# A change to a kernel

A Trainium2 kernel in Tile. Each change is traced through the code before it is run; then its result is given, and at the end why.

## The inputs

The reference program's inputs, by name, type and shape:

~~~text
x: float32 [32, 128, 512]
cond_1024: float32 [32, 512]
L0_cond_ln_g: float32 [512]
L0_cond_ln_b: float32 [512]
L0_cond_Wg: float32 [512, 512]
L0_cond_bg: float32 [512]
L0_cond_Wb: float32 [512, 512]
L0_cond_bb: float32 [512]
L0_cond_Wqkv: float32 [1536, 512]
L0_cond_bqkv: float32 [1536]
L0_cond_Wp: float32 [512, 512]
L0_cond_bp: float32 [512]
L0_cond_W1: float32 [2048, 512]
L0_cond_b1: float32 [2048]
L0_cond_W2: float32 [512, 2048]
L0_cond_b2: float32 [512]
L1_cond_norm1_w: float32 [512]
L1_cond_film1_w: float32 [512, 1024]
L1_cond_film1_b: float32 [1024]
L1_cond_q_w: float32 [512, 512]
L1_cond_q_b: float32 [512]
L1_cond_k_w: float32 [512, 512]
L1_cond_k_b: float32 [512]
L1_cond_v_w: float32 [512, 512]
L1_cond_v_b: float32 [512]
L1_cond_proj_w: float32 [512, 512]
L1_cond_proj_b: float32 [512]
L1_cond_norm2_w: float32 [512]
L1_cond_film2_w: float32 [512, 1024]
L1_cond_film2_b: float32 [1024]
L1_cond_mlp_w1: float32 [512, 2048]
L1_cond_mlp_b1: float32 [2048]
L1_cond_mlp_w2: float32 [2048, 512]
L1_cond_mlp_b2: float32 [512]
~~~

## The kernel

This version passes the check below.

~~~python
from contextlib import ExitStack
import concourse.bass as bass
import concourse.tile as tile
from concourse import mybir
from concourse.bass import ts
from concourse.masks import make_identity
from concourse._compat import with_exitstack
FP = mybir.dt.float32
FR = mybir.dt.float32r
AF = mybir.ActivationFunctionType
ALU = mybir.AluOpType
AX = mybir.AxisListType
B, N, D = 32, 128, 512
P = 128
KC = D // P
HEADS, HD = 16, 32
F = 4 * D
FC = F // P
G = 4
NG = B // G
EPS_LN = 1e-5
EPS_RMS = 1e-6
ISD = float(D) ** -0.5
C_BQ0, C_BK0, C_BV0, C_BK1, C_BV1, C_B1 = range(0, 24, 4)
NCOLS = C_B1 + FC
(R_BG, R_LNG, R_LNB, R_BB, R_SC1, R_SH1, R_N1, R_SC2, R_SH2, R_N2,
 R_BP0, R_BP1, R_B2, R_BQ1) = range(14)
PARTS = ((0, 0), (0, 1), (1, 0))
@with_exitstack
def cond_seq_kernel(ctx: ExitStack, tc, x, condT, wcond, w0, w1, wk1, wm1, wm2, cols, rows, out):
    nc = tc.nc
    ctx.enter_context(nc.allow_non_contiguous_dma(reason="broadcast rows"))
    const = ctx.enter_context(tc.tile_pool(name="const", bufs=1))
    big = ctx.enter_context(tc.tile_pool(name="big", bufs=19))
    dp = ctx.enter_context(tc.tile_pool(name="dp", bufs=6))
    pp = ctx.enter_context(tc.tile_pool(name="pp", bufs=8))
    lp = ctx.enter_context(tc.tile_pool(name="lp", bufs=7))
    sm = ctx.enter_context(tc.tile_pool(name="sm", bufs=4))
    dram = ctx.enter_context(tc.tile_pool(name="dram", bufs=1, space=bass.MemoryType.DRAM))
    ps_mm = ctx.enter_context(tc.tile_pool(name="ps_mm", bufs=2, space=bass.MemoryType.PSUM))
    ps_s = ctx.enter_context(tc.tile_pool(name="ps_s", bufs=2, space=bass.MemoryType.PSUM))
    ps_e = ctx.enter_context(tc.tile_pool(name="ps_e", bufs=4, space=bass.MemoryType.PSUM))
    def mm_tile(name):
        return ps_mm.tile([P, D], FP, tag="mm", name=name)
    def s_tile(name):
        return ps_s.tile([P, D], FP, tag="s", name=name)
    def e_bank(name):
        return ps_e.tile([P, D], FP, tag="e", name=name)
    def w_tile(name, dt=FR, shape=(P, KC, D)):
        return big.tile(list(shape), dt, tag="w", name=name)
    def d_tile(name, dt=FR, shape=(P, 2, D)):
        return dp.tile(list(shape), dt, tag="d", name=name)
    def p_tile(name, dt=FP, shape=(P, D)):
        return pp.tile(list(shape), dt, tag="p", name=name)
    def l_tile(name):
        return lp.tile([P, D], FP, tag="l", name=name)
    def r_tile(name):
        return const.tile([P, D], FP, tag="row", bufs=3, name=name)
    def chunks(t, n=KC):
        return t.rearrange("p (c f) -> p c f", c=n)
    def load(t, src, by=None):
        (by or nc.sync).dma_start(out=t, in_=src)
        return t
    def row_of(r, n=P, make=p_tile):
        t = make(f"row{r}")
        load(t[:n], rows[r].partition_broadcast(n))
        return t
    ident = const.tile([P, P], FP, name="ident")
    make_identity(nc, ident)
    nc.scalar.preload_act_table_set("natural_log_exp_and_others")
    neghalf = const.tile([P, 1], FP, name="neghalf")
    nc.gpsimd.memset(neghalf, -0.5)
    ones = const.tile([P, P], FP, name="ones")
    nc.gpsimd.memset(ones, 1.0)
    col = load(const.tile([P, NCOLS], FP, name="col"), cols)
    cT = load(const.tile([P, KC, B], FP, name="cT"), condT)
    pick = const.tile([P, G, P], FR, name="pick")
    rootd = const.tile([P, HD], FP, name="rootd")
    nc.vector.memset(rootd, float(D) ** 0.5)
    nmx = [const.tile([P, 4, 32], FP, name=f"nmx{j}") for j in range(2)]
    for t in nmx:
        nc.gpsimd.memset(t, 0.0)
    def split_sb(pair, sl, src, eng=None):
        hi, lo = (t[sl] for t in pair)
        nc.vector.tensor_copy(hi, src)
        (eng or nc.gpsimd).tensor_tensor(lo, src, hi.bitcast(FP), ALU.subtract)
    def split_ps(pair, sl, ps):
        hi, lo = (t[sl] for t in pair)
        nc.scalar.copy(hi, ps)
        nc.vector.tensor_tensor(lo, ps, hi.bitcast(FP), ALU.subtract)
    def w_pair(name):
        return w_tile(f"{name}h"), w_tile(f"{name}l")
    def d_pair(name):
        t = d_tile(name)
        return t[:, 0], t[:, 1]
    def load_split(name, src):
        pair = w_pair(name)
        for k in range(KC):
            st = load(p_tile(f"{name}s{k}"), src[:, k])
            split_sb(pair, (slice(None), k), st, nc.vector if k % 2 else nc.gpsimd)
        return pair
    def split_w(pair, raw, k, eng):
        hi, lo = (t[:, k] for t in pair)
        nc.scalar.copy(hi, raw[:, k])
        eng.tensor_tensor(lo, raw[:, k], hi.bitcast(FP), ALU.subtract)
    def sub(pair, *sl):
        return tuple(t[(slice(None), *sl)] for t in pair)
    def mm3(make, terms, done=None):
        calls = [(a[pa], b[pb]) for a, b in terms for pa, pb in PARTS]
        n = len(calls)
        st = {}
        def call(j):
            if j == 0:
                st["ps"] = make()
            nc.tensor.matmul(st["ps"], *calls[j], start=(j == 0), stop=(j == n - 1))
            if j == n - 1 and done:
                done(st["ps"])
        return [lambda j=j: call(j) for j in range(n)]
    def blocks(stream, n):
        def block(j):
            for call in stream[j : j + n]:
                call()
        return [lambda j=j: block(j) for j in range(0, len(stream), n)]
    def run(*streams):
        order = sorted(
            ((j + 0.5) / len(s), i, j) for i, s in enumerate(streams) for j in range(len(s))
        )
        for _, i, j in order:
            streams[i][j]()
    mod = [dram.tile([B, 2, D], FP, name=f"mod{j}") for j in range(3)]
    def cond_l0(wc, rows4, sel4):
        ps, psg = mm_tile("psc"), mm_tile("pscg")
        for q in (0, 96):
            nc.tensor.matmul(ps[q : q + B], sel4[:, q : q + 32], rows4, start=True, stop=False)
        nc.tensor.matmul(psg[:64], sel4[:, 32:96], rows4, start=True, stop=True)
        lng, lnb, a, b = (p_tile(f"c{nm}")[:B] for nm in ("lng", "lnb", "a", "b"))
        nc.scalar.copy(lng, psg[:B])
        nc.scalar.copy(lnb, psg[32 : 32 + B])
        yield
        for k in range(KC):
            for j, q in enumerate((0, 96)):
                nc.tensor.matmul(
                    ps[q : q + B], cT[:, k, :], wc[k // 2][:, 2 * j + k % 2],
                    start=False, stop=(k == KC - 1),
                )
        nc.scalar.copy(b, ps[96 : 96 + B])
        pairs = d_tile("cs")
        def parts(j, t):
            nc.sync.dma_start(out=mod[0][:, j], in_=t)
            nc.vector.tensor_copy(pairs[:B, j], t)
            nc.vector.tensor_tensor(
                pairs[32 : 32 + B, j], t, pairs[:B, j].bitcast(FP), ALU.subtract
            )
        nc.vector.tensor_tensor(a, ps[:B], lng, ALU.mult)
        parts(0, a)
        yield [pairs[: 2 * B, 0]]
        nc.vector.tensor_tensor(lnb, ps[:B], lnb, ALU.mult)
        nc.vector.tensor_tensor(b, b, lnb, ALU.add)
        parts(1, b)
        yield [pairs[: 2 * B, 1]]
    def cond_w(j):
        return load(w_tile(f"wc{j}", FP), wcond[:, j])
    def cond_layer(i, r_sc, r_sh, r_n):
        ws = [cond_w(2 + 2 * i + j) for j in range(2)]
        a = p_tile(f"ca{i}")
        for j, r in enumerate((r_sc, r_sh)):
            load(a[32 * j : 32 * j + 32], rows[r].partition_broadcast(32))
        n = row_of(r_n, B)[:B]
        def work():
            ps = mm_tile(f"psc{i}")
            for k in range(KC):
                for j in range(2):
                    nc.tensor.matmul(
                        ps[32 * j : 32 * j + 32], cT[:, k, :], ws[j][:, k],
                        start=(k == 0), stop=(k == KC - 1),
                    )
            nc.vector.tensor_tensor(a[: 2 * B], ps[: 2 * B], a[: 2 * B], ALU.add)
            nc.vector.scalar_tensor_tensor(a[:B], a[:B], 1.0, n, ALU.add, ALU.mult)
            for j in range(2):
                nc.sync.dma_start(out=mod[1 + i][:, j], in_=a[32 * j : 32 * j + 32])
        return work
    def mod_rows(layer, b):
        t = d_tile(f"mod{layer}_{b}", FP)
        load(
            t.rearrange("p a d -> p (a d)"),
            mod[layer][b].rearrange("a d -> (a d)").partition_broadcast(P),
        )
        return t[:, 0], t[:, 1]
    xs = [[x[ts(b, P), :] for b in range(B)]]
    for n in range(2):
        xs.append([dram.tile([P, D], FP, name=f"xs{n}_{b}") for b in range(B)])
    def load_x(layer, b, tag="x"):
        return load(l_tile(f"{tag}{layer}_{b}"), xs[layer][b])
    def stats_of(name, t, kind):
        st = sm.tile([P, 6], FP, tag="st", name=f"st{name}")
        nc.vector.bn_stats(st, t)
        mv = sm.tile([P, 2], FP, tag="mv", name=f"mv{name}")
        nc.vector.bn_aggr(mv, st)
        v = sm.tile([P, 1], FP, tag="v", name=f"v{name}")
        if kind == "ln":
            nc.vector.tensor_scalar(v, mv[:, 1:2], EPS_LN, None, ALU.add)
        else:
            nc.vector.scalar_tensor_tensor(
                v, mv[:, 0:1], mv[:, 0:1], mv[:, 1:2], ALU.mult, ALU.add
            )
            nc.vector.tensor_scalar(v, v, EPS_RMS, None, ALU.add)
        r = sm.tile([P, 1], FP, tag="r", name=f"r{name}")
        nc.gpsimd.tensor_tensor(r, v, neghalf, ALU.pow)
        return mv[:, 0:1], r
    hs = {}
    def spread(name, parts, b, sel):
        ps = mm_tile(name)
        nc.tensor.matmul(ps, sel[:, b], parts, start=True, stop=True)
        return ps
    class Prep:
        def __init__(self, layer, b, X=None, modulation=None):
            self.layer, self.b, self.name = layer, b, f"n{layer}_{b}"
            self.X = load_x(layer, b) if X is None else X
            self.sc, self.sh = modulation or mod_rows(layer, b)
            if layer == 1 and b % G == 0:
                us1[b // G] = sm.tile([P, G], FP, tag="us", name=f"us{self.name}")
        def stats(self):
            self.m, self.r = stats_of(self.name, self.X, "rms" if self.layer else "ln")
        def first(self):
            self.stats()
            self.scaled()
        def scaled(self):
            m = self.m
            self.h = p_tile(f"h{self.name}")
            if self.layer == 0:
                nc.vector.scalar_tensor_tensor(
                    self.h, self.X, m, self.sc, ALU.subtract, ALU.mult
                )
        def second(self):
            h, r = self.h, self.r
            if self.layer == 0:
                nc.vector.scalar_tensor_tensor(h, h, r, self.sh, ALU.mult, ALU.add)
                return
            nc.vector.scalar_tensor_tensor(h, self.X, r, self.sc, ALU.mult, ALU.mult)
            if self.layer == 2:
                nc.vector.tensor_tensor(h, h, self.sh, ALU.add)
                return
            nc.gpsimd.tensor_tensor(h, h, self.sh, ALU.add)
        def third(self):
            if self.layer != 1:
                return
            g, i = divmod(self.b, G)
            nc.vector.scalar_tensor_tensor(
                self.X, self.h, 1.0, wu, ALU.mult, ALU.mult, accum_out=us1[g][:, i : i + 1]
            )
        def rest(self):
            g, i = divmod(self.b, G)
            if i == 0:
                hs[self.layer, g] = (
                    w_pair(self.name),
                    w_tile(f"{self.name}f", FP) if self.layer == 1 else None,
                )
            pair, full = hs[self.layer, g]
            ps = s_tile(f"pst{self.name}")
            for c in range(KC):
                nc.tensor.transpose(ps[:, ts(c, P)], self.h[:, ts(c, P)], ident)
            sl = (slice(None), slice(None), ts(i, P))
            if self.layer == 1:
                hi, lo = (t[sl] for t in pair)
                nc.scalar.copy(full[sl], chunks(ps))
                nc.scalar.copy(hi, chunks(ps))
                nc.gpsimd.tensor_tensor(lo, full[sl], hi.bitcast(FP), ALU.subtract)
            else:
                split_ps(pair, sl, chunks(ps))
    us1 = {}
    def prep(*a):
        p = Prep(*a)
        p.first()
        p.second()
        p.third()
        return p.rest
    row0 = r_tile("row0")
    wu = r_tile("wu")
    row1 = r_tile("row1")
    W0 = {}
    qk, vs, es, os_, mT = {}, {}, {}, {}, {}
    def weighted(name, w, o):
        acc = p_tile(name)
        nc.vector.tensor_scalar(acc, w[0], col[:, o : o + 1], None, ALU.mult)
        for k in range(1, KC):
            nc.vector.scalar_tensor_tensor(
                acc, w[k], col[:, o + k : o + k + 1], acc, ALU.mult, ALU.add
            )
        return acc
    def over_rows(name, acc):
        ps = mm_tile(name)
        nc.tensor.matmul(ps, ones, acc, start=True, stop=True)
        return ps
    def l0_row(got):
        acc, bp = got
        nc.vector.scalar_tensor_tensor(
            row0, over_rows("psrow0", acc), ISD, bp, ALU.mult, ALU.add
        )
    def values0(b):
        g, i = divmod(b, G)
        hT = hs[0, g][0]
        def done(ps):
            if i == 0:
                vs[g] = w_tile(f"v{g}", FP)
            nc.scalar.copy(vs[g][:, i], ps)
        return mm3(
            lambda: mm_tile(f"psv{b}"),
            [(sub(hT, k, ts(i, P)), sub(W0["v"], k)) for k in range(KC)],
            done,
        )
    def qk0(s):
        g, c = divmod(s, KC)
        hT = hs[0, g][0]
        qk[s] = d_tile(f"qk{s}", FP)
        streams = []
        for a, (nm, bias) in enumerate((("q", C_BQ0), ("k", C_BK0))):
            def done(ps, a=a, bias=bias):
                nc.scalar.activation(
                    qk[s][:, a], ps, AF.Identity, bias=col[:, bias + c : bias + c + 1], scale=1.0
                )
            streams.append(mm3(
                lambda nm=nm: mm_tile(f"ps{nm}{s}"),
                [(sub(W0[nm], k, ts(c, P)), sub(hT, k)) for k in range(KC)],
                done,
            ))
        return streams
    def energies(s):
        banks = [e_bank(f"pse{s}_{r}") for r in range(4)]
        q, k = qk[s][:, 0], qk[s][:, 1]
        def call(i, r):
            nc.tensor.matmul(
                banks[r][:, ts(i, P)],
                q[32 * r : 32 * r + 32, ts(i, P)],
                k[32 * r : 32 * r + 32, ts(i, P)],
                start=True, stop=True,
            )
        run([lambda i=i, r=r: call(i, r) for i in range(G) for r in range(4)])
        t = nmx[s % 2]
        nm = sm.tile([P, 4, G], FP, tag="nm", name=f"nm{s}")
        for r in range(4):
            nc.vector.tensor_reduce(nm[:, r], chunks(banks[r]), AX.X, ALU.max, negate=True)
        nc.vector.tensor_copy(t[:, :, :G].bitcast(FR), nm)
        nc.vector.tensor_tensor(t[:, :, G : 2 * G], nm, t[:, :, :G], ALU.subtract)
    def maxima(s):
        ps = e_bank(f"psm{s}")[:, :P]
        nc.tensor.transpose(ps, nmx[s % 2].rearrange("p r j -> p (r j)"), ident)
        mT[s] = sm.tile([P, P], FR, tag="mT", name=f"mT{s}", bufs=2)
        nc.scalar.copy(mT[s], ps)
    def exponentials(s):
        banks = [e_bank(f"pst{s}_{r}") for r in range(4)]
        q, k = qk[s][:, 0], qk[s][:, 1]
        for i in range(G):
            for r in range(4):
                rr = slice(32 * r, 32 * r + 32)
                nc.tensor.matmul(
                    banks[r][:, ts(i, P)], pick[rr, i], mT[s][rr], start=True, stop=False
                )
            for r in range(4):
                rr = slice(32 * r, 32 * r + 32)
                nc.tensor.matmul(
                    banks[r][:, ts(i, P)], k[rr, ts(i, P)], q[rr, ts(i, P)],
                    start=False, stop=True,
                )
        es[s] = []
        for r in range(4):
            e = p_tile(f"e{s}_{r}")
            nc.scalar.activation(e, banks[r], AF.Exp)
            es[s].append(e)
    def heads_out(s):
        g, c = divmod(s, KC)
        e, v = es.pop(s), vs[g]
        if c == 0:
            os_[g] = w_pair(f"o{g}")
        pso, pss = s_tile(f"pso{s}"), s_tile(f"pss{s}")
        for i in range(G):
            for r in range(4):
                rr = slice(32 * r, 32 * r + 32)
                nc.tensor.matmul(
                    pso[rr, ts(i, P)], v[:, i, 32 * (4 * c + r) : 32 * (4 * c + r) + 32],
                    e[r][:, ts(i, P)], start=True, stop=True,
                )
        for r in range(4):
            nc.tensor.matmul(
                pss[32 * r : 32 * r + 32], rootd, e[r], start=True, stop=True
            )
        w = p_tile(f"rs{s}")
        nc.scalar.activation(w, pss, AF.Ln)
        nc.scalar.activation(w, w, AF.Exp, scale=-1.0)
        nc.vector.tensor_tensor(pss, pss, w, ALU.mult)
        nc.vector.tensor_tensor(w, pso, w, ALU.mult)
        nc.vector.scalar_tensor_tensor(w, pss, 2.0, w, ALU.subtract, ALU.mult, reverse0=True)
        hi, lo = (t[:, c] for t in os_[g])
        nc.scalar.copy(hi, w)
        nc.gpsimd.tensor_tensor(lo, w, hi.bitcast(FP), ALU.subtract)
    class End:
        def __init__(self, b):
            self.b = b
            self.X = load_x(0, b, "xe")
            self.sc, self.sh = mod_rows(0, b)
        def bias(self):
            nc.gpsimd.tensor_tensor(self.X, self.X, row0, ALU.add)
        def stream(self):
            g, i = divmod(self.b, G)
            def done(ps):
                self.ps = ps
            return mm3(
                lambda: mm_tile(f"psp{self.b}"),
                [(sub(os_[g], k, ts(i, P)), sub(W0["p"], k)) for k in range(KC)],
                done,
            )
        def add(self):
            nc.vector.tensor_tensor(self.X, self.ps, self.X, ALU.add)
        def first(self):
            X = self.X
            m, self.r = stats_of(f"e{self.b}", X, "ln")
            self.t = p_tile(f"te{self.b}")
            nc.vector.scalar_tensor_tensor(self.t, X, m, self.sc, ALU.subtract, ALU.mult)
            nc.gpsimd.tensor_tensor(X, X, self.sh, ALU.add)
        def second(self):
            X = self.X
            nc.vector.scalar_tensor_tensor(X, self.t, self.r, X, ALU.mult, ALU.add)
            nc.sync.dma_start(out=xs[1][self.b], in_=X)
    cq = const.tile([P, KC], FP, name="cq")
    W1 = {}
    def l1_wu(acc):
        nc.scalar.copy(wu, over_rows("pswu", acc))
    w1d = [dram.tile([P, KC, D], FP, name=f"w1dm{q}") for q in "hl"]
    def l1_m(a, bb):
        banks = [e_bank(f"psm{c}") for c in range(KC)]
        def call(k, c):
            nc.tensor.matmul(
                banks[c], a[k][:, ts(c, P)], bb[k], start=(k == 0), stop=(k == KC - 1)
            )
        def done(c):
            pair = d_pair(f"w1m{c}")
            split_ps(pair, (slice(None),), banks[c])
            for t, q in zip(pair, w1d):
                nc.sync.dma_start(out=q[:, c], in_=t.bitcast(FP))
        return [lambda k=k, c=c: call(k, c) for k in range(KC) for c in range(KC)], done
    def l1_load():
        W1["m"] = w_pair("w1m")
        for t, q in zip(W1["m"], w1d):
            load(t.bitcast(FP), q)
    def l1_vp(a, bb, c):
        if c == 0:
            W1["vp"] = w_pair("w1vp")
        ps = mm_tile(f"psvp{c}")
        for k in range(KC):
            nc.tensor.matmul(ps, a[:, k], bb[k], start=(k == 0), stop=(k == KC - 1))
        split_ps(W1["vp"], (slice(None), c), ps)
    def l1_cq(c):
        w, bq = load(p_tile(f"wk{c}"), wk1[:, c]), row_of(R_BQ1)
        def work():
            nc.vector.scalar_tensor_tensor(
                w, w, 1.0, bq, ALU.mult, ALU.mult, accum_out=cq[:, c : c + 1]
            )
        return work
    def l1_row(got):
        acc, bp = got
        nc.vector.tensor_tensor(row1, over_rows("psrow1", acc), bp, ALU.add)
    Ts, V1, S1 = {}, {}, {}
    def keys1(g):
        hT = hs[1, g][0]
        Ts[g] = w_tile(f"T{g}", FP)
        calls = []
        for c in range(KC):
            def done(ps, c=c):
                nc.scalar.activation(
                    Ts[g][:, c], ps, AF.Identity, bias=cq[:, c : c + 1], scale=1.0
                )
            calls.append(mm3(
                lambda c=c: (e_bank if g or c else mm_tile)(f"psT{g}_{c}"),
                [(sub(W1["m"], k, ts(c, P)), sub(hT, k)) for k in range(KC)],
                done,
            ))
        return calls
    def values1(g):
        hT = hs[1, g][0]
        calls = []
        for i in range(G):
            def done(ps, i=i):
                if i % 2 == 0:
                    V1[g, "t"] = w_tile(f"V{g}_{i}", FR, (P, 2, 2, D))
                t = V1[g, "t"]
                V1[g, i] = t[:, i % 2, 0], t[:, i % 2, 1]
                split_ps(V1[g, i], (slice(None),), ps)
            calls.append(mm3(
                lambda i=i: mm_tile(f"psV{g}_{i}"),
                [(sub(hT, k, ts(i, P)), sub(W1["vp"], k)) for k in range(KC)],
                done,
            ))
        return calls
    def scores1(g):
        full = hs[1, g][1]
        ps = e_bank(f"pss{g}")
        S1[g] = ps
        def call(i, c):
            nc.tensor.matmul(
                ps[:, ts(i, P)], Ts[g][:, c, ts(i, P)], full[:, c, ts(i, P)],
                start=(c == 0), stop=(c == KC - 1),
            )
        return [lambda i=i, c=c: call(i, c) for i in range(G) for c in range(KC)]
    def softmax1(g):
        ps, us = S1[g], us1[g]
        nm = sm.tile([P, G], FP, tag="nm", name=f"nm1_{g}")
        nc.vector.tensor_reduce(nm, chunks(ps), AX.X, ALU.max)
        nc.vector.tensor_tensor(nm, nm, us, ALU.add)
        nc.vector.tensor_tensor(nm, us, nm, ALU.subtract)
        nc.vector.tensor_scalar(nm, nm, ISD, None, ALU.mult)
        total = sm.tile([P, G], FP, tag="total", name=f"total1_{g}")
        e = p_tile(f"e1_{g}")
        for i in range(G):
            nc.scalar.activation(
                e[:, ts(i, P)], ps[:, ts(i, P)], AF.Exp,
                bias=nm[:, i : i + 1], scale=ISD, accum_out=total[:, i : i + 1],
            )
        S1[g] = e, total
    def divided1(g):
        e, total = S1[g]
        inv = sm.tile([P, G], FP, tag="inv", name=f"inv1_{g}")
        nc.vector.reciprocal(inv, total)
        nc.vector.tensor_tensor(
            chunks(e), chunks(e), inv[:, :, None].to_broadcast([P, G, P]), ALU.mult
        )
        S1[g] = e
    def turn1(g):
        e = S1[g]
        pst = s_tile(f"psaT{g}")
        for i in range(G):
            nc.tensor.transpose(pst[:, ts(i, P)], e[:, ts(i, P)], ident)
        aT = d_pair(f"aT{g}")
        split_ps(aT, (slice(None),), pst)
        S1[g] = aT
    class Out:
        def __init__(self, b):
            self.b = b
            self.X = load_x(1, b, "xe")
        def bias(self):
            nc.gpsimd.tensor_tensor(self.X, self.X, row1, ALU.add)
        def stream(self):
            X = self.X
            g, i = divmod(self.b, G)
            def done(ps):
                nc.vector.tensor_tensor(X, ps, X, ALU.add)
                nc.sync.dma_start(out=xs[2][self.b], in_=X)
            return mm3(
                lambda: e_bank(f"pso1_{self.b}"), [(sub(S1[g], ts(i, P)), V1[g, i])], done
            )
    wa, wb = {}, {}
    def layer2(g):
        hT = hs[2, g][0]
        def hidden(f):
            ps = mm_tile(f"psh{g}_{f}")
            run(mm3(
                lambda: ps,
                [(sub(wa[f // 4], k, ts(f % 4, P)), sub(hT, k)) for k in range(KC)],
            ))
            u = p_tile(f"u{g}_{f}")
            nc.scalar.activation(u, ps, AF.Gelu, bias=col[:, C_B1 + f : C_B1 + f + 1], scale=1.0)
            pair = d_pair(f"u{g}_{f}s")
            split_sb(pair, (slice(None),), u, nc.vector)
            return pair
        us = []
        for f in range(3):
            us.append(hidden(f))
            yield
        accs = [e_bank(f"acc{g}_{i}") for i in range(G)]
        for f in range(FC):
            if 3 <= f + 2 < FC:
                us.append(hidden(f + 2))
            between(g, f)
            for i in range(G):
                for j, (pa, pb) in enumerate(PARTS):
                    nc.tensor.matmul(
                        accs[i], us[f][pa][:, ts(i, P)], wb[f // 4][pb][:, f % 4, :],
                        start=(f == 0 and j == 0), stop=(f == FC - 1 and j == len(PARTS) - 1),
                    )
        for i in range(G):
            b = g * G + i
            X = load_x(2, b, "xe")
            nc.gpsimd.tensor_tensor(X, X, row2, ALU.add)
            nc.vector.tensor_tensor(X, accs[i], X, ALU.add)
            nc.sync.dma_start(out=out[ts(b, P), :], in_=X)
    STEPS = KC * NG
    ENGINES = mybir.EngineType
    ordered = {ENGINES.PE, ENGINES.DVE, ENGINES.Activation, ENGINES.Pool}
    def by_chunk(tiles, j):
        return [tiles[k // 2][:, 2 * j + k % 2] for k in range(KC)]
    def load_two(name, src, by=None):
        tiles = [w_tile(f"{name}{h}", FP) for h in range(2)]
        for k in range(KC):
            dst = tiles[k // 2].rearrange("p (j k) d -> p j k d", j=2)[:, :, k % 2]
            load(dst, src[:, :2, k], by)
        return tiles
    raw, L1 = {}, {}
    with tc.manual_schedule(engines=ordered):
        rows4 = p_tile("rows4")[:4]
        load(rows4, rows[R_BG : R_BB + 1])
        wc = load_two("wc", wcond)
        X0 = [load_x(0, i) for i in range(G)]
        sel4 = p_tile("sel4")[:4, :P]
        nc.vector.tensor_copy(
            sel4.rearrange("p (r j) -> p r j", r=4), ident[:4, :4, None].to_broadcast([4, 4, 32])
        )
        sel = p_tile("sel", FR, (P, G, P))[: 2 * B]
        for j in range(2):
            nc.vector.tensor_copy(
                sel[32 * j : 32 * j + B],
                ident[32 * j : 32 * j + B, 32 * j : 32 * j + G, None].to_broadcast([B, G, P]),
            )
        cond = cond_l0(wc, rows4, sel4)
        next(cond)
        w1r = load_two("w1r", w1, nc.scalar)
        l1a, l1b = (by_chunk(w1r, j) for j in range(2))
        for r in range(4):
            rows_r = slice(32 * r, 32 * r + 32)
            nc.vector.tensor_tensor(
                pick[rows_r],
                ident[rows_r, 32 * r : 32 * r + G, None].to_broadcast([32, G, P]),
                ident[rows_r, 32 * r + G : 32 * r + 2 * G, None].to_broadcast([32, G, P]),
                ALU.add,
            )
        preps = [Prep(0, i, X0[i], (None, None)) for i in range(G)]
        parts = next(cond)
        for nm, j in (("q", 0), ("k", 1), ("v", 2)):
            raw[nm] = load(w_tile(f"w0r{nm}", FP), w0[:, j], nc.scalar)
        preps[0].stats()
        parts += next(cond)
        preps[1].stats()
        W0.update({nm: w_pair(f"w0{nm}") for nm in "qk"})
        product, product_end = l1_m(l1a, l1b)
        run(product[:4])
        for i, p in enumerate(preps):
            p.sc, p.sh = (spread(f"spread{i}{j}", parts[j], i, sel) for j in range(2))
            p.scaled()
            p.second()
            if i + 2 < G:
                preps[i + 2].stats()
            run(product[4 + 2 * i : 6 + 2 * i])
            if i:
                preps[i - 1].rest()
            if i == 1:
                for k in range(KC):
                    split_w(W0["q"], raw["q"], k, nc.gpsimd)
        run(product[12:])
        preps[-1].rest()
        for k in range(KC):
            split_w(W0["k"], raw["k"], k, nc.vector)
        first = [Prep(0, G), Prep(0, G + 1)]
        raw["p"] = load(w_tile("w0rp", FP), w0[:, 3])
        W0["v"] = w_pair("w0v")
        for k in range(KC):
            if k % 2 == 0:
                product_end(k)
                product_end(k + 1)
            split_w(W0["v"], raw["v"], k, nc.vector if k == 3 else nc.gpsimd)
        for stream in qk0(0):
            run(stream)
        for p in first:
            p.first()
            p.second()
        run(values0(0))
        run(values0(1))
        first[0].rest()
        for i in range(2, G):
            run(values0(i))
        W0["p"] = w_pair("w0p")
    ready = first[1]
    def l1_chunk(j, c):
        return load(p_tile(f"w1c{j}_{c}", FP, (P, KC, P)), w1[:, j, :, ts(c, P)])
    def row_stage():
        t = load(w_tile("w1r3", FP), w1[:, 3])
        L1[3] = [t[:, k] for k in range(KC)]
    def stage(work, get):
        def begin():
            got = get()
            return lambda: work(got)
        return begin
    extras = {
        0: stage(l1_wu, lambda: weighted("wwu", l1a, C_BK1)),
        1: stage(
            l0_row,
            lambda: (weighted("wrow0", [raw["p"][:, k] for k in range(KC)], C_BV0), row_of(R_BP0)),
        ),
        2: lambda: cond_layer(0, R_SC1, R_SH1, R_N1),
        3: lambda: cond_layer(1, R_SC2, R_SH2, R_N2),
        26: row_stage,
        27: stage(l1_row, lambda: (weighted("wrow1", L1[3], C_BV1), row_of(R_BP1))),
    }
    for c in range(KC):
        extras[8 + 2 * c] = lambda c=c: L1.update(cq=l1_cq(c))
        extras[9 + 2 * c] = lambda: L1["cq"]()
        extras[STEPS - KC + c] = stage(
            lambda a, c=c: l1_vp(a, L1[3], c), lambda c=c: l1_chunk(2, c)
        )
    FIRST1 = STEPS - G - 1
    def coming(s):
        if s + G + 2 < B:
            return Prep(0, s + G + 2)
        return Prep(1, s - FIRST1) if s >= FIRST1 else None
    with tc.manual_schedule(engines=ordered):
        new, end = coming(0), None
        staged = None
        for s in range(STEPS):
            q, k = qk0(s + 1) if s + 1 < STEPS else ([], [])
            energies(s)
            if ready:
                ready.third()
                ready.rest()
            if new:
                new.first()
            if end:
                end.bias()
            run(q)
            if s == STEPS - 1:
                staged()
                staged = None
            maxima(s)
            if end:
                run(end.stream())
                end.add()
                end.first()
            elif staged:
                staged()
                staged = None
            if new:
                new.second()
            exponentials(s)
            if end:
                end.second()
            if s == 0:
                staged = extras[0]()
            if s < KC:
                split_w(W0["p"], raw["p"], s, nc.gpsimd)
            coming_stage = extras[s + 1]() if s + 1 in extras else None
            run(k)
            if s == STEPS - 1:
                K = keys1(0)
                run(K[0])
            heads_out(s)
            ready, new = new, coming(s + 1) if s + 1 < STEPS else None
            end = End(s + 1 - G) if s + 1 >= G else None
            if s + G < B:
                run(values0(s + G))
            if staged:
                staged()
            staged = coming_stage
            if s == STEPS - 2:
                l1_load()
        ends = [end]
        ready.third()
        ready.rest()
        new = Prep(1, G + 1)
        for u in range(3 * G - 1):
            if u % 3 == 0:
                new.first()
                ready, new = new, Prep(1, G + 2 + u // 3)
            elif u % 3 == 1 and u < 9:
                ready.second()
            i, q = divmod(u, 2)
            if i < G and q:
                ends[i].bias()
                run(ends[i].stream())
                ends[i].add()
                ends[i].first()
                if i + 1 < G:
                    ends.append(End((NG - 1) * G + i + 1))
            else:
                if u == 2 * (G - 1):
                    V = values1(0)
                run(K[i + 1] if i + 1 < G else V[max(i - G + 1, u - 2 * G + 1)])
                if 0 < i <= G and not q:
                    ends[i - 1].second()
            if u % 3 == 2 and u < 9:
                ready.third()
                ready.rest()
        def w_piece(name, src, pair, k):
            st = load(p_tile(f"{name}s{k}"), src[:, k])
            split_sb(pair, (slice(None), k), st, nc.vector if k % 2 else nc.gpsimd)
        def preparation(j):
            return Prep(1, j) if j < B else Prep(2, j - B) if j < B + G else None
        for g in range(NG - 1):
            K, V = keys1(g + 1), values1(g + 1)
            outs = []
            run(scores1(g))
            softmax1(g)
            for u in range(2 * G):
                if u < G:
                    outs.append(Out(g * G + u))
                if u % 2 == 0:
                    if ready:
                        ready.second()
                elif new:
                    new.first()
                run(K[u] if u < G else V[u - G])
                if u % 2:
                    if ready:
                        ready.third()
                        ready.rest()
                    ready, new = new, preparation(new.b + (new.layer - 1) * B + 1) if new else None
                if u == 0:
                    divided1(g)
                if u == 1:
                    turn1(g)
                if 1 <= u <= G:
                    outs[u - 1].bias()
                if 3 <= u <= 6:
                    run(outs[u - 3].stream())
                if g == NG - 2:
                    d, src, nm = ((wa, wm1, "a"), (wb, wm2, "b"))[u // G]
                    if u % G == 0:
                        d[0] = w_pair(f"w2{nm}0")
                    w_piece(f"w2{nm}0", src[:, 0], d[0], u % G)
        g = NG - 1
        outs = [Out(g * G + i) for i in range(G)]
        run(scores1(g))
        softmax1(g)
        mlp = layer2(0)
        next(mlp)
        divided1(g)
        next(mlp)
        turn1(g)
        for o in outs:
            o.bias()
        next(mlp)
        for o in outs:
            run(o.stream())
    def ff(q):
        wa[q] = load_split(f"w2a{q}", wm1[:, q])
    def fb(q):
        wb[q] = load_split(f"w2b{q}", wm2[:, q])
    ff(1)
    fb(1)
    row2 = load(r_tile("row2"), rows[R_B2].partition_broadcast(P))
    rest2 = {}
    def between(g, f):
        if g == 0 and f < 8 and f % 2 == 0:
            (ff, fb)[f // 2 % 2](2 + f // 4)
        if g + 1 == NG:
            return
        b = (g + 1) * G
        i, q = divmod(f, 3)
        if i < G and q == 0:
            rest2[i] = prep(2, b + i)
        if i < G and q == 2:
            rest2[i]()
    for g in range(NG):
        for _ in mlp if g == 0 else layer2(g):
            pass
def kernel(**inputs):
    import numpy as np
    import concourse.bacc as bacc
    from concourse.bass_utils import run_bass_kernel_spmd
    a = {k: np.asarray(v) for k, v in inputs.items()}
    def by_parts(*ws):
        w = np.concatenate(ws, axis=1)
        k, m = w.shape
        return w.reshape(k // P, P, m // D, D).transpose(1, 2, 0, 3)
    def chunked(v):
        return v.reshape(-1, P).T
    wqkv = a["L0_cond_Wqkv"].reshape(D, 3, D)
    bqkv = a["L0_cond_bqkv"].reshape(D, 3)
    f1b, f2b = a["L1_cond_film1_b"], a["L1_cond_film2_b"]
    cols = np.concatenate(
        [
            chunked(v)
            for v in (
                bqkv[:, 0], bqkv[:, 1], bqkv[:, 2],
                a["L1_cond_k_b"], a["L1_cond_v_b"], a["L1_cond_mlp_b1"],
            )
        ],
        axis=1,
    )
    rows = np.stack(
        [
            a["L0_cond_bg"], a["L0_cond_ln_g"], a["L0_cond_ln_b"], a["L0_cond_bb"],
            f1b[:D], f1b[D:], a["L1_cond_norm1_w"], f2b[:D], f2b[D:], a["L1_cond_norm2_w"],
            a["L0_cond_bp"], a["L1_cond_proj_b"], a["L1_cond_mlp_b2"], a["L1_cond_q_b"],
        ]
    )
    feeds = {
        "x": a["x"].reshape(B * N, D),
        "condT": a["cond_1024"].reshape(B, KC, P).transpose(2, 1, 0),
        "wcond": by_parts(
            a["L0_cond_Wg"].T, a["L0_cond_Wb"].T, a["L1_cond_film1_w"], a["L1_cond_film2_w"]
        ),
        "w0": by_parts(wqkv[:, 0].T, wqkv[:, 1].T, wqkv[:, 2].T, a["L0_cond_Wp"].T),
        "w1": by_parts(
            a["L1_cond_q_w"].T, a["L1_cond_k_w"].T, a["L1_cond_v_w"].T, a["L1_cond_proj_w"]
        ),
        "wk1": a["L1_cond_k_w"].reshape(KC, P, D).transpose(1, 0, 2),
        "wm1": by_parts(a["L1_cond_mlp_w1"]),
        "wm2": a["L1_cond_mlp_w2"].reshape(4, KC, P, D).transpose(2, 0, 1, 3),
        "cols": cols,
        "rows": rows,
    }
    nc = bacc.Bacc("TRN2", target_bir_lowering=False, num_devices=1, dynamic_dma_scratch_size=4096)
    arrays, args = {}, []
    for name, v in feeds.items():
        v = np.ascontiguousarray(v)
        arrays[f"in_{name}"] = v
        args.append(
            nc.dram_tensor(
                f"in_{name}", v.shape, mybir.dt.from_np(v.dtype), kind="ExternalInput"
            ).ap()
        )
    args.append(nc.dram_tensor("out_dram", (B * N, D), FP, kind="ExternalOutput").ap())
    with tile.TileContext(nc, schedule_with_timeline_sim=True) as tc:
        cond_seq_kernel(tc, *args)
    r = run_bass_kernel_spmd(nc, [arrays], core_ids=[0])
    return r.results[0]["out_dram"].reshape(B, N, D)
~~~

## The check

Each version is built for the chip and then run in the instruction-level simulator with its race detector on. The run must end, and the outputs must be finite and agree with the reference within bounds. A version can fail by a data race, a semaphore race, a deadlock, NaN or inf, wrong values, a read of memory that it has not written, or a refusal by the build. The simulator fills memory that was never written with NaN and refuses most reads of bytes that still belong to an earlier tile. Tile gives a tile its slot at its first write; tiles of one tag take their slots in the order in which the code first writes them, while other ready work may be reordered; a deadlock over slots is found when the kernel is built.

## Change 1, to the kernel above

~~~diff
--- before.py
+++ after.py
@@ -393,10 +393,11 @@
         nc.scalar.copy(hi, w)
         nc.gpsimd.tensor_tensor(lo, w, hi.bitcast(FP), ALU.subtract)
     class End:
-        def __init__(self, b):
+        def __init__(self, b, late=False):
             self.b = b
             self.X = load_x(0, b, "xe")
-            self.sc, self.sh = mod_rows(0, b)
+            if not late:
+                self.sc, self.sh = mod_rows(0, b)
         def bias(self):
             nc.gpsimd.tensor_tensor(self.X, self.X, row0, ALU.add)
         def stream(self):
@@ -410,6 +411,12 @@
             )
         def add(self):
             nc.vector.tensor_tensor(self.X, self.ps, self.X, ALU.add)
+        def put_off(self):
+            self.held = dram.tile([P, D], FP, name=f"held{self.b}")
+            nc.sync.dma_start(out=self.held, in_=self.X)
+        def take_up(self):
+            self.X = load(l_tile(f"xl{self.b}"), self.held)
+            self.sc, self.sh = mod_rows(0, self.b)
         def first(self):
             X = self.X
             m, self.r = stats_of(f"e{self.b}", X, "ln")
@@ -565,37 +572,56 @@
             us.append(hidden(f))
             yield
         accs = [e_bank(f"acc{g}_{i}") for i in range(G)]
+        coming, outs = {}, []
         for f in range(FC):
             if 3 <= f + 2 < FC:
                 us.append(hidden(f + 2))
-            between(g, f)
+            if g == 0:
+                for piece in pieces[f]:
+                    piece()
+            if g + 1 < NG:
+                if f == 0:
+                    coming[0] = Prep(2, (g + 1) * G)
+                i, q = divmod(f, 4)
+                if q == 0:
+                    coming[i].first()
+                if q == 1:
+                    coming[i].second()
+                    if i + 1 < G:
+                        coming[i + 1] = Prep(2, (g + 1) * G + i + 1)
+            if f >= FC - G:
+                outs.append(load_x(2, g * G + f - FC + G, "xe"))
+            if f == FC - 1:
+                for X in outs:
+                    nc.gpsimd.tensor_tensor(X, X, row2, ALU.add)
             for i in range(G):
                 for j, (pa, pb) in enumerate(PARTS):
                     nc.tensor.matmul(
                         accs[i], us[f][pa][:, ts(i, P)], wb[f // 4][pb][:, f % 4, :],
                         start=(f == 0 and j == 0), stop=(f == FC - 1 and j == len(PARTS) - 1),
                     )
-        for i in range(G):
-            b = g * G + i
-            X = load_x(2, b, "xe")
-            nc.gpsimd.tensor_tensor(X, X, row2, ALU.add)
+            if g + 1 < NG and f % 4 == 2:
+                coming[f // 4].rest()
+        for i, X in enumerate(outs):
             nc.vector.tensor_tensor(X, accs[i], X, ALU.add)
-            nc.sync.dma_start(out=out[ts(b, P), :], in_=X)
+            nc.sync.dma_start(out=out[ts(g * G + i, P), :], in_=X)
     STEPS = KC * NG
     ENGINES = mybir.EngineType
     ordered = {ENGINES.PE, ENGINES.DVE, ENGINES.Activation, ENGINES.Pool}
     def by_chunk(tiles, j):
         return [tiles[k // 2][:, 2 * j + k % 2] for k in range(KC)]
-    def load_two(name, src, by=None):
+    def load_two(name, src):
         tiles = [w_tile(f"{name}{h}", FP) for h in range(2)]
         for k in range(KC):
             dst = tiles[k // 2].rearrange("p (j k) d -> p j k d", j=2)[:, :, k % 2]
-            load(dst, src[:, :2, k], by)
+            load(dst, src[:, :2, k])
         return tiles
     raw, L1 = {}, {}
     with tc.manual_schedule(engines=ordered):
         rows4 = p_tile("rows4")[:4]
         load(rows4, rows[R_BG : R_BB + 1])
+        w1r = load_two("w1r", w1)
+        l1a, l1b = (by_chunk(w1r, j) for j in range(2))
         wc = load_two("wc", wcond)
         X0 = [load_x(0, i) for i in range(G)]
         sel4 = p_tile("sel4")[:4, :P]
@@ -610,8 +636,8 @@
             )
         cond = cond_l0(wc, rows4, sel4)
         next(cond)
-        w1r = load_two("w1r", w1, nc.scalar)
-        l1a, l1b = (by_chunk(w1r, j) for j in range(2))
+        product, product_end = l1_m(l1a, l1b)
+        run(product[:8])
         for r in range(4):
             rows_r = slice(32 * r, 32 * r + 32)
             nc.vector.tensor_tensor(
@@ -628,21 +654,18 @@
         parts += next(cond)
         preps[1].stats()
         W0.update({nm: w_pair(f"w0{nm}") for nm in "qk"})
-        product, product_end = l1_m(l1a, l1b)
-        run(product[:4])
         for i, p in enumerate(preps):
             p.sc, p.sh = (spread(f"spread{i}{j}", parts[j], i, sel) for j in range(2))
             p.scaled()
             p.second()
             if i + 2 < G:
                 preps[i + 2].stats()
-            run(product[4 + 2 * i : 6 + 2 * i])
+            run(product[8 + 2 * i : 10 + 2 * i])
             if i:
                 preps[i - 1].rest()
             if i == 1:
                 for k in range(KC):
                     split_w(W0["q"], raw["q"], k, nc.gpsimd)
-        run(product[12:])
         preps[-1].rest()
         for k in range(KC):
             split_w(W0["k"], raw["k"], k, nc.vector)
@@ -667,7 +690,7 @@
         W0["p"] = w_pair("w0p")
     ready = first[1]
     def l1_chunk(j, c):
-        return load(p_tile(f"w1c{j}_{c}", FP, (P, KC, P)), w1[:, j, :, ts(c, P)])
+        return load(d_tile(f"w1c{j}_{c}", FP, (P, KC, P)), w1[:, j, :, ts(c, P)])
     def row_stage():
         t = load(w_tile("w1r3", FP), w1[:, 3])
         L1[3] = [t[:, k] for k in range(KC)]
@@ -739,7 +762,7 @@
                 run(K[0])
             heads_out(s)
             ready, new = new, coming(s + 1) if s + 1 < STEPS else None
-            end = End(s + 1 - G) if s + 1 >= G else None
+            end = End(s + 1 - G, s + 1 == STEPS) if s + 1 >= G else None
             if s + G < B:
                 run(values0(s + G))
             if staged:
@@ -762,15 +785,13 @@
                 ends[i].bias()
                 run(ends[i].stream())
                 ends[i].add()
-                ends[i].first()
+                ends[i].put_off()
                 if i + 1 < G:
-                    ends.append(End((NG - 1) * G + i + 1))
+                    ends.append(End((NG - 1) * G + i + 1, True))
             else:
                 if u == 2 * (G - 1):
                     V = values1(0)
                 run(K[i + 1] if i + 1 < G else V[max(i - G + 1, u - 2 * G + 1)])
-                if 0 < i <= G and not q:
-                    ends[i - 1].second()
             if u % 3 == 2 and u < 9:
                 ready.third()
                 ready.rest()
@@ -785,8 +806,15 @@
             run(scores1(g))
             softmax1(g)
             for u in range(2 * G):
-                if u < G:
-                    outs.append(Out(g * G + u))
+                if 0 < u <= G:
+                    outs.append(Out(g * G + u - 1))
+                late = ends[g] if g < G else None
+                if late and u == 0:
+                    late.take_up()
+                if late and u == 2:
+                    late.first()
+                if late and u == 4:
+                    late.second()
                 if u % 2 == 0:
                     if ready:
                         ready.second()
@@ -802,8 +830,8 @@
                     divided1(g)
                 if u == 1:
                     turn1(g)
-                if 1 <= u <= G:
-                    outs[u - 1].bias()
+                if 2 <= u <= G + 1:
+                    outs[u - 2].bias()
                 if 3 <= u <= 6:
                     run(outs[u - 3].stream())
                 if g == NG - 2:
@@ -825,28 +853,19 @@
         next(mlp)
         for o in outs:
             run(o.stream())
-    def ff(q):
-        wa[q] = load_split(f"w2a{q}", wm1[:, q])
-    def fb(q):
-        wb[q] = load_split(f"w2b{q}", wm2[:, q])
-    ff(1)
-    fb(1)
-    row2 = load(r_tile("row2"), rows[R_B2].partition_broadcast(P))
-    rest2 = {}
-    def between(g, f):
-        if g == 0 and f < 8 and f % 2 == 0:
-            (ff, fb)[f // 2 % 2](2 + f // 4)
-        if g + 1 == NG:
-            return
-        b = (g + 1) * G
-        i, q = divmod(f, 3)
-        if i < G and q == 0:
-            rest2[i] = prep(2, b + i)
-        if i < G and q == 2:
-            rest2[i]()
-    for g in range(NG):
-        for _ in mlp if g == 0 else layer2(g):
-            pass
+        row2 = load(r_tile("row2"), rows[R_B2].partition_broadcast(P))
+        pieces = [[] for _ in range(FC)]
+        order = [(d, src, nm, q, k) for q in range(1, 4) for d, src, nm in
+                 ((wa, wm1, "a"), (wb, wm2, "b")) for k in range(KC)]
+        def piece(d, src, nm, q, k):
+            if k == 0:
+                d[q] = w_pair(f"w2{nm}{q}")
+            w_piece(f"w2{nm}{q}", src[:, q], d[q], k)
+        for n, args in enumerate(order):
+            pieces[max(0, (n - 1) // 3)].append(lambda args=args: piece(*args))
+        for g in range(NG):
+            for _ in mlp if g == 0 else layer2(g):
+                pass
 def kernel(**inputs):
     import numpy as np
     import concourse.bacc as bacc
~~~

### Trace

1. The diff, hunk by hunk.
- `End.__init__`: `late=True` skips `mod_rows`, so two halves of a tag "d" tile are fetched later.
- `put_off`/`take_up`: a new DRAM tile `held{b}` [128,512], a store of X, a reload into a tag "l" tile, then `mod_rows`.
- `layer2`: `between` is replaced by `pieces[f]`; Prep(2, ...) is spread at f%4 = 0, 1, 2; `load_x(2, ...)` moves to f = 12..15; the row2 adds move to f = 15.
- `load_two`: loses `by`; `w1r` is loaded before `wc`.
- `l1_m` product: 8 calls after the first `next(cond)`, then 2 per prep.
- `l1_chunk`: tag "p" becomes tag "d".
- Step loop and tail: the last four Ends are late, with `put_off` in place of `first`/`second`.
- Layer 1 loop: `take_up`, `first`, `second` at u = 0, 2, 4; Outs start one trip later.
- End of kernel: row2, the weight pieces and all eight MLP groups move inside `with tc.manual_schedule(engines=ordered)`. Among the touched tags are "w" (19), "p" (8), "d" (6), "l" (7), "e" (4) and "row" (3).

2. Opening product. `l1_m` returns 16 calls. The new code issues `product[:8]`, then `product[8 + 2 * i : 10 + 2 * i]` for i = 0..3, which gives 8..15. All 16 are issued once each and in k-major order. The four e banks each hold one group, with start at k = 0 and stop at k = 3. `l1a, l1b` now come into being before the call. `product_end(k)` still comes after. This closes.

3. `l1_chunk` in the d tag. The shape (P, KC, P) in fp32 is 4*128*4 = 2048 bytes, while a d slot is 2*512*4 = 4096 bytes. `l1_vp` reads `a[:, k]`, a [128,128] fp32 stationary operand. Size and dtype close.

4. Deferred Ends. `put_off` stores X after `add`, into `held`. For b = 28, `take_up` comes at g = 0, u = 0, and reads `self.held`, written by that store. `first` at u = 2 uses `self.sc`, set by `take_up`. `second` at u = 4 writes `xs[1][28]`. The reader of xs[1][28] is Prep(1, 28) and Out(28). Does Prep(1, 28) load first? After the tail, `new` is about Prep(1, 5) or 6 at the start of g = 0, and one Prep is built every two u, so four per g. b = 28 is reached near g = 5 or 6. The fourth End (b = 31) is written at g = 3, u = 4, also before. Tile tracks the DRAM tile dependency. This closes.

5. Names in the MLP. `row2` and `pieces` are bound before the fourth resume of `mlp`; the first three `next(mlp)` stop at the `yield` after hidden(0..2) and do not touch them. The local `coming = {}` hides the outer function only in `layer2`. The names close. row2 takes the slot of a row tile whose last use is over: row0 is last read by `end.bias` in the tail.

6. Weight pieces by hand. `max(0, (n - 1) // 3)` over n = 0..23 gives n 0-3 at f=0, 4-6 at f=1, 7-9 at f=2, 10-12 at f=3, 13-15 at f=4, 16-18 at f=5, 19-21 at f=6, 22-23 at f=7. The order is wa1 (0-3), wb1 (4-7), wa2 (8-11), wb2 (12-15), wa3 (16-19), wb3 (20-23). hidden(4) at f=2 needs wa1, complete at f=0. hidden(8) at f=6 needs wa2, complete at f=3. hidden(12) at f=10 needs wa3, complete at f=6. The matmuls of f=4, 8, 12 need wb1, wb2, wb3, complete at f=2, 4, 7. Every producer is ahead of its reader.

7. Are there enough w slots? `big` has `bufs=19`, and each hi or lo tile takes one. For g = 0:
- hs[2,0] is a pair (2), read by `hidden` up to hidden(15), issued at f = 13.
- `coming[0].rest()` at f = 2 opens hs[2,1], i = 0, hence `w_pair` (2).
- wa0, wb0, wa1, wb1, wa2, wb2, wa3 are open by f = 6: 14 tiles. All are read again in every g up to 7, so none is released.
Sum at f = 6 before n = 20: 2 + 2 + 14 = 18. Piece n = 20 opens wb3: hi takes slot 19, lo needs a twentieth.

8. What can free a slot then? The layer 1 tiles, even if all are already gone, are not in the 18. The weights stay to g = 7. hs[2,1] is read in g = 1. Only hs[2,0] can go, and only after hidden(15) at f = 13. So the question is whether hidden(9)..hidden(15) can pass the blocked write.

9. The blocked write is on Pool: `split_sb(..., nc.vector if k % 2 else nc.gpsimd)` with k = 0 runs `(eng or nc.gpsimd).tensor_tensor(lo, ...)`. Piece n = 21 (k = 1), in the same f = 6 list, writes the same lo tile on DVE. That tile has no slot until its first write is placed. In `ordered`, DVE, PE, Activation and Pool keep the code's order. hidden(9) at f = 7 ends in `split_sb(pair, ..., u, nc.vector)`, both halves on DVE, after the blocked DVE write. The accumulation of f = 9 on PE reads `us[9]`, and the PE instructions of hidden(12) and later sit behind it. So hidden(15) cannot be reached. The cycle is: lo of wb3 waits for hs[2,0]; hs[2,0] waits for hidden(15); hidden(15) waits on PE for us[9]; us[9] waits on DVE behind wb3's k = 1 lo.

10. Is the count at odds with the passing kernel? It too has 16 weight tiles plus two hs[2] pairs, 20 against 19, with `rest2[i]()` at f = 2. The difference is the place: there `ff`, `fb`, `between` and the group loop stood outside `manual_schedule`, so ready hidden work could go ahead of the waiting lo write, and hs[2,g] was freed. Inside the block that freedom is gone, so the same shortage is no longer harmless.

11. A second place, had g = 0 been survived: in g = 1, 16 weights + hs[2,1] = 18. At f = 2, `coming[0].rest()` opens hs[2,2]: `nc.scalar.copy(hi, ps)` takes 19, and the lo on DVE in `split_ps` needs 20. It blocks DVE before hidden(5), while hidden(15) of g = 1 is still needed to free hs[2,1]. It is the same cycle.

12. Remaining places. X loads for `outs`: four l tiles from f = 12..15, against 7 slots with at most one coming Prep X, fits. The four `accs` use the four e banks, the previous group's read by the closing adds. No illegal operand: the Pool adds of row2 read only SBUF, and `accs[i]` is read by VectorE, which respects the rule of the Trainium skill's PSUM page that GpSimd cannot touch PSUM.

13. Weighing. The w-tag shortage does not depend on timing: 20 tiles are live by code order and the four engines are held to that order. It is met while the schedule is built, before any value could be computed. The forecast is a deadlock over slots found by the build.

Verdict before the run: it deadlocks (chance of passing: 4 in 100).

### Result

The version deadlocked.

~~~text
DeadlockException: Deadlock detected!
Tile x2_9_10314 (needed by I-10315, InstDMACopy from kernel.py::62) is waiting for a slot of tag 'l' of pool 'lp' (bufs=7); all of that tag's slots are held by x2_6_9839, x2_7_10004, x2_8_10268, xe2_0_10115, xe2_1_10149, xe2_2_10163, xe2_3_10184.
Tile w2b3l_9878 (needed by I-9882, InstTensorTensor from kernel.py::86) is waiting for a slot of tag 'w' of pool 'big' (bufs=19); all of that tag's slots are held by n2_0h_9201, n2_0l_9202, n2_4h_9700, n2_4l_9701, w2a0h_9169, w2a0l_9170, w2a1h_9562, w2a1l_9563, w2a2h_9678, w2a2l_9679, w2a3h_9823, w2a3l_9824, w2b0h_9324, w2b0l_9325, w2b1h_9624, w2b1l_9625, w2b2h_9735, w2b2l_9736, w2b3h_9877.
If the tiles on a line above must be live at the same time, raise bufs= for their tag or give some of them another tag.
  line 927, in kernel: with tile.TileContext(nc, schedule_with_timeline_sim=True) as tc:
~~~

## Trying a fix

Steps 7 to 9 found it: `w2b3l_9878` lacks a twentieth slot; `n2_0h_9201`/`n2_0l_9202` and `n2_4h_9700`/`n2_4l_9701` are the two pairs. `x2_9_10314` follows: `x2_6` and `x2_7` await their blocked `second`. Opening the next pair after `hidden(15)` also closes step 11's place.

~~~diff
--- before.py
+++ after.py
@@ -601,6 +601,7 @@
                         start=(f == 0 and j == 0), stop=(f == FC - 1 and j == len(PARTS) - 1),
                     )
-            if g + 1 < NG and f % 4 == 2:
-                coming[f // 4].rest()
+            if g + 1 < NG and f >= FC - 2:
+                for i in range(2 * (f - FC + 2), 2 * (f - FC + 4 - 1)):
+                    coming[i].rest()
         for i, X in enumerate(outs):
             nc.vector.tensor_tensor(X, accs[i], X, ALU.add)
~~~

Sixteen weight tiles and one pair make 18. At f = 14 the next pair's lo needs slot 20, but `hidden(15)`, the old pair's last reader, precedes it in code order. The cost is four h tiles kept until f = 14 or 15; with one u or piece tile that is about five of eight p slots. The l tag holds four outs and at most one coming X. A wrong value or race in the MLP that the deadlock hid remains possible, but looks unlikely. Chance of passing: 85 in 100.

The patched version passed the check.

The run confirms, in the check and not on a chip, that the moved `rest()` calls cure the slot deadlock, and the check found no second fault behind it. The weight pieces and all eight groups stay in the ordered block, so the change is kept. Given up is the spread of the four `rest()` calls over f = 2, 6, 10, 14; they now come at f = 14 and 15, and four `h` tiles live longer. Whether fewer moved calls would do was not run.

## Why change 1 failed

The deciding rule is in the code and the stated check: a tile takes its slot at its first write, and `tc.manual_schedule(engines=ordered)` keeps four engines in code order. The last reader of the tile to be released must therefore not wait, through that fixed order or through its data, on the write that waits for the slot. Before the change the same shortage was harmless, because the MLP loop stood outside that block and ready work could pass the waiting write.

On a chip. The build stops while the instructions are being ordered, so no program exists and nothing reaches a chip.

The trace in hindsight. Steps 7 to 9 decided it, and the message bears out their count.

Step 4 is false in two places. "`new` is about Prep(1, 5) or 6" should be Prep(1, 9), and "b = 28 is reached near g = 5 or 6" should be g = 4, u = 5. Its conclusion stands, since End 28 is written at g = 0.

Step 12's "at most one coming Prep X" holds in code order but not at the stall: the message shows x2_6, x2_7 and x2_8 beside four xe tiles, all 7 slots. These loads are issued by `nc.sync`, outside the ordered engines, and ran ahead of their stalled readers. The try's "at most one coming X" repeats this count and likewise holds only in code order.

Step 11's second place was never reached by the failing version. The patched version opens the pair after hidden(15) in every group that opens one, and passed.

To carry over. When a loop is moved inside an ordered schedule, recount each tag's live tiles at every first write, and check that the last reader of the tile to be released does not wait, by the fixed order of the engines or by data, on the write that needs the slot. Placing that reader and all that it needs ahead of the write in code order is one way to be sure of it. Loads left out of that order may run ahead and fill their own tag as well.
